# A change to a kernel

A Trainium2 kernel in raw Bass. Each change is traced through the code before it is run; then its result is given, and at the end why.

## The inputs

From the reference program:

~~~python
kernel_name = 'mk_seq_preln_d1_jaxref_r4_938cf9'
~~~

The reference program's inputs, by name, type and shape:

~~~text
L0_attn_hidden_states: float32 [8, 512, 512]
L0_attn_wq_a: float32 [384, 512]
L0_attn_q_norm_w: float32 [384]
L0_attn_wq_b: float32 [3072, 384]
L0_attn_wkv_a: float32 [192, 512]
L0_attn_kv_norm_w: float32 [128]
L0_attn_wkv_b: float32 [4096, 128]
L0_attn_wo: float32 [512, 2048]
L0_ffn_gate_w: float32 [512, 1536]
L0_ffn_up_w: float32 [512, 1536]
L0_ffn_down_w: float32 [1536, 512]
L0_ffn_gate_scale: float32 [1536]
L0_ffn_up_scale: float32 [1536]
L0_ffn_down_scale: float32 [512]
~~~

## The kernel

This version passes the check below. Parts that the changes do not touch are left out, as marked.

~~~python
from contextlib import ExitStack
import concourse.bass as bass
import numpy as np
from concourse import mybir
F32 = mybir.dt.float32
F16 = mybir.dt.float16
F8 = mybir.dt.float8e4
I32 = mybir.dt.int32
U16 = mybir.dt.uint16
ALU = mybir.AluOpType
ACT = mybir.ActivationFunctionType
AX_X = mybir.AxisListType.X
P = 128
B, S, H = 8, 512, 512
NH = 16
QL, KL = 384, 128
DN, DR, DV = 128, 64, 128
DQK = DN + DR
FF = 1536
NT = S // P
NK = H // P
# ... lines 22 to 24 left out
EPS_LN = 1e-5
EPS_RMS = 1e-6
XS = 2.0**6
# ... lines 28 to 37 left out
PROJ = 1.0 / (XS * WS)
# ... lines 39 to 54 left out
B_PLAIN = 2
N_DUO = NH // 2 - 1
HB = H // 2
# ... lines 58 to 70 left out
RSQRT_OPS = 9
RMS_N = RSQRT_OPS
def build(nc, x, w_a, w_pe, w_nope, w_k, w_v, w_o, norm_cols, kv_norm_row, w_ffn,
          gate_scale, up_scale, down_scale, ident_d, cos_d, sin_d, out):
    ctx = ExitStack()
    with ctx:
        def sb(name, shape, dt):
            return ctx.enter_context(nc.sbuf_tensor(name, shape, dt))
        def sem(name):
            return ctx.enter_context(nc.semaphore(name))
        WA = sb("WA", [P, 2, NK, QL + KL + DR], F16)
        WAB = sb("WAB", [P, 2, NH, QL], F16)
        WPE = sb("WPE", [P, 2, NQ, NH * DR], F16)
        WVO = sb("WVO", [P, NH, 2, H], F16)
        WFF = sb("WFF", [P, 3 * NK * FF], F16)
        W3 = WFF[:, :].rearrange("p (c w k f) -> p c w k f", c=NF, w=3, k=NK)
        WG, WU, WD = W3[:, :, 0], W3[:, :, 1], WFF[:, :].rearrange("p (c w d) -> p c w d", c=NF, w=3)[:, :, 2]
        ident = sb("ident", [P, P], F32)
        cosT = sb("cosT", [P, NT, HR], F32)
        sinT = sb("sinT", [P, NT, HR], F32)
        gsc = sb("gsc", [P, NF], F32)
        usc = sb("usc", [P, NF], F32)
        ncol = sb("ncol", [P, NQ + 1], F32)
        bn = sb("bn", [P, NT, 6], F32)
        mv = sb("mv", [P, NT, 2], F32)
        ss = sb("ss", [P, NT, 2], F32)
        rs_v = sb("rs_v", [P, 8], F32)
        rs_y = sb("rs_y", [P, 8], F32)
        rs_t = sb("rs_t", [P, 8], F32)
        rs_u = sb("rs_u", [P, 8], F32)
        rs_x = sb("rs_x", [P, NT], F32)
        rs_s = sb("rs_s", [P, NT, 2], F32)
        mx = sb("mx", [P, NT], F32)
        shift = sb("shift", [P, NT], F32)
        esum = sb("esum", [P, 2, NT], F32)
        dsum = sb("dsum", [P, NT], F32)
        rden = sb("rden", [P, NT], F32)
# ... lines 108 to 113 stand in the diff
            size = {F32: 4, F16: 2, F8: 1, U16: 2}[dt]
            n = int(np.prod(shape))
            assert at % 4 == 0 and n * size % 4 == 0 and at + n * size <= ARENA_B, (at, shape)
            v = arena[:, at // 4:(at + n * size) // 4]
            if dt is not F32:
                v = v.bitcast(dt)
            if len(shape) == 1:
                return v
            names = "abcde"[:len(shape)]
            return v.rearrange(f"p ({' '.join(names)}) -> p {' '.join(names)}",
                               **{c: s for c, s in zip(names, shape)})
        at = [0]
        def take(nbytes):
            a = at[0]
            at[0] += nbytes
# ... lines 129 to 133 left out
        XN2 = carve(o_pbuf, F32, NT, H)
        TH = carve(o_pbuf, F32, 2, S)
        GT = carve(o_pbuf + 4096, F32, 2, S)
        YT = carve(o_pbuf, F32, NT, H)
        FT = carve(o_pbuf + 8192, F32, 2, S)
        FU = carve(o_pbuf + 12288, F16, 4, 2, S)
        DSC = carve(o_pbuf + 20480, F32, H)
# ... lines 141 to 176 left out
        XHL = carve(o_pbuf + 8192, F16, 2, NT, H)
        XR = carve(o_xr, F32, NT, H)
        XN = carve(o_xn, F32, NT, H)
        XT1 = carve(o_xn, F16, 2, NT, NK, P)
        STG = carve(o_xt, F16, 2, NT, H)
        STG_FIRST = WFF[:, 3 * NK * FF - 2 * NT * H:].rearrange("p (a t h) -> p a t h", a=2, t=NT)
        assert at[0] <= ARENA_B, at[0]
# ... lines 184 to 189 left out
        assert 8 * n_blk == 2 * N_DUO * 2 * H
        T32 = carve(o_misc, F32, 4, HB)
        XE = carve(o_misc, F32, 2, HB)
        dsum_duo = sb("dsum_duo", [P, 2, NT], F32)
        rden_duo = sb("rden_duo", [P, 2, NT], F32)
# ... lines 195 to 200 left out
        o_gk = (3 * NK * FF - 2 * NT * H) // 2
        g_k = wff32[:, o_gk:o_gk + NH * KL].rearrange("p (h n) -> p h n", h=NH)
        g_kn = carve(o_qpe + 1024 + 4 * NH * KL, F32, KL)
        o_gv = (3 * NK * FF - 2 * NT * H) // 2 - NH * KL
# ... lines 205 to 234 left out
        TURN_STEPS = {7: (0, 0), 9: (1, 0), 11: (0, 1), 12: (1, 1)}
        def by_pool(b, i, t):
            return (b - B_PLAIN) * (2 * N_DUO + N_TWO) + (2 * i + t - 1 if i < N_TWO else i + N_TWO + 1)
        def by_act(b, i, t):
            return (b - B_PLAIN) * (6 * N_DUO - N_TWO) + (2 * i if i < N_TWO else 3 * i - N_TWO) + t + 1
        def halves_landed(b, i):
            return (b * (NH // 2) + i // 2) * 32
        def half_cols(half):
            return slice(2 * half * P, 2 * half * P + 2 * P)
        def any_bank(n):
            return SC[:, n, :] if n < 4 else bank[n - 4][:, :]
        s = {n: sem(n) for n in (
            "ld_id", "ld_const", "ld_ncol", "ld_a", "ld_pe", "ld_k", "ld_v", "ld_x", "ld_res", "ld_dsc",
# ... lines 248 to 254 stand in the diff
            "sp", "ex", "ph", "pl", "den", "rden", "ctp", "cth", "ctl", "outp", "outr",
            "gu", "th", "gt", "ft", "fh", "fl", "dn", "yt", "yo", "yv",
            "sq", "t_plain", "t_sum", "t_hi", "t_lo", "t_out", "dsn", "rdn", "nm", "nm3", "x_hi", "x_sum", "x_lo", "w_early", "w_late",
        )}
        f_ld = [sem(f"f_ld{i}") for i in range(2)]
        qt_t = [sem(f"qt_t{half}") for half in range(2)]
        q1_t = [sem(f"q1_t{i}") for i in range(2)]
        x_t = [[sem(f"x_t{p}{half}") for half in range(2)] for p in range(2)]
        p_t = [[sem(f"p_t{i}{h}") for h in range(2)] for i in range(2)]
        ld_x0 = [sem(f"ld_x0{t}") for t in range(NT)]
        ld_nope = [sem(f"ld_nope{q}") for q in range(4)]
        ld_o = [sem(f"ld_o{q}") for q in range(4)]
        class Chain:
            def __init__(self, eng, name, base):
                self.eng, self.sem, self.base, self.n = eng, s[name], base, 0
            def add(self, ins):
                self.n += 1
                ins.then_inc(self.sem, 1)
            def wait(self):
                self.eng.wait_ge(self.sem, self.base + self.n)
            def link(self, ins):
                self.add(ins)
                self.wait()
        def tile(t):
            return slice(t * P, (t + 1) * P)
# ... lines 280 to 325 left out
        def _(sp):
# ... lines 327 to 353 left out
            def prob_rows_hi(g, par, half):
                two = slice(2 * half, 2 * half + 2)
                sp.wait_ge(s["ph"], NT * g + 2 * half + 2)
                sp.sem_inc(s["turn"])
                sp.dma_start_transpose(PT[:, par, 0, two].rearrange("p t k q -> p (t k) q"),
                                       PH[:, par, two, :].rearrange("p t k -> p (t k)")).then_inc(p_t[par][half], 16)
            def prob_rows_lo(g, par, half):
                two = slice(2 * half, 2 * half + 2)
                sp.wait_ge(s["pl"], 2 * g + half + 1)
                sp.sem_inc(s["turn"])
                sp.dma_start_transpose(PT[:, par, 1, two].rearrange("p t k q -> p (t k) q"),
                                       PL[:, par, two, :].rearrange("p t k -> p (t k)")).then_inc(p_t[par][half], 16)
# ... lines 366 to 401 left out
            def next_input(b):
                sp.wait_ge(s["qkv"], (b + 1) * 2 * NT)
# ... lines 404 to 406 left out
                for half in range(2):
                    two = slice(2 * half, 2 * half + 2)
                    sp.dma_start(XN[:, two], xb[bass.ds(b + 1, 1), :, two].rearrange("a p t d -> (a p) t d")).then_inc(
                        s["ld_x"], 16)
            def turn_input(b, p, stg):
                sp.wait_ge(s["xs"], (b + 1) * 2 * NT)
                for half in range(2):
                    two = slice(2 * half, 2 * half + 2)
                    sp.sem_inc(s["turn"])
                    sp.dma_start_transpose(XT1[:, p, two].rearrange("p t k q -> p (t k) q"),
                                           stg[:, p, two, :].rearrange("p t h -> p (t h)")).then_inc(s["xt1"], 16)
            def turn_input_part(b, p, half):
                two = slice(2 * half, 2 * half + 2)
                sp.wait_ge(s["xs"], b * 2 * NT + 4 + 2 * p + 4 * half - 2 * p * half)
                sp.sem_inc(s["turn"])
                sp.dma_start_transpose(XT1[:, p, two].rearrange("p t k q -> p (t k) q"),
                                       STG[:, p, two, :].rearrange("p t h -> p (t h)")).then_inc(s["xt1"], 16)
            def turn_rows(b, half):
                two = slice(2 * half, 2 * half + 2)
                for p, made in enumerate(("xth", "xtl")):
                    sp.wait_ge(s[made], (b + 1) * NT + 2 * half + 2)
                    sp.sem_inc(s["turn"])
                    sp.dma_start_transpose(XTT[:, p, two].rearrange("p t k q -> p (t k) q"),
                                           XHL[:, p, two, :].rearrange("p t h -> p (t h)")).then_inc(x_t[p][half], 16)
            def query_rows(a, half):
                two = slice(2 * half, 2 * half + 2)
                for p, made in enumerate(("qsh", "qsl")):
                    sp.wait_ge(s[made], a * NT + 2 * half + 2)
                    sp.sem_inc(s["turn"])
                    sp.dma_start_transpose(QT[:, p, two].rearrange("p t k q -> p (t k) q"),
                                           query_halves(a)[:, p, two, :].rearrange("p t n -> p (t n)")).then_inc(qt_t[half], 16)
# ... lines 438 to 467 left out
            def batch(b, last, first=False, plain=False, ahead=True):
                base = b * NH
                stg = STG_FIRST if first else STG
                for i in range(NH):
# ... lines 472 to 489 left out
                    if i == (0 if plain else 1) and not first:
                        sp.wait_ge(s["stored"], b * (16 * NT))
                        sp.dma_start(XR, xb[bass.ds(b, 1)].rearrange("a p t d -> (a p) t d")).then_inc(s["ld_res"], 16)
# ... lines 493 to 506 left out
                sp.dma_start(DSC, down_scale.rearrange("(a d) -> a d", a=1).broadcast_to((P, H))).then_inc(s["ld_dsc"], 16)
# ... lines 508 to 510 left out
                if first:
                    sp.wait_ge(s["qkv"], 2 * 2 * NT)
# ... lines 513 to 533 left out
                for t in range(NT):
# ... lines 535 to 538 left out
                    sp.dma_start(ob[bass.ds(b, 1), :, t].rearrange("a p d -> (a p) d"), XR[:, t]).then_inc(s["stored"], 16)
# ... lines 540 to 550 left out
            sp.dma_start(XR, x[0].rearrange("(t p) d -> p t d", p=P)).then_inc(s["ld_res"], 16)
# ... lines 552 to 566 left out
        def _(pe):
# ... lines 568 to 595 left out
            def x_transposes(u, t, src):
                pe.wait_ge(s["xn"], u * NT + t + 1)
                for k in range(NK):
                    m = pe.transpose(SC[:, t, tile(k)], src[:, t, tile(k)], ident[:])
                m.then_inc(s["xtp"], 1)
            def latent(which, t, setup=False, a=None):
                xt = (lambda p, k: XT[:, p, k, tile(t)]) if setup else (lambda p, k: XT1[:, p, t, k, :])
                c0, c1 = (0, QL) if which == "q" else (QL, NA)
                dst = latent_banks(setup, a)[which][t][:, 0:c1 - c0]
                for k in range(NK):
                    m = mul3(pe, dst, lambda p: xt(p, k), lambda p: WA[:, p, k, c0:c1], k == 0, k == NK - 1)
                m.then_inc(s["qkv"], 1)
            def first_latent():
                dst = latent_banks(True)["q"][0][:, 0:QL]
                pe.wait_ge(s["w_hi"], N_A)
                pe.wait_ge(s["xth"], 1)
                for p, q in ((0, 0), (0, 1), (1, 0)):
                    if q == 1:
                        pe.wait_ge(s["w_lo"], N_A)
                    if p == 1:
                        pe.wait_ge(s["xtl"], 1)
# ... lines 617 to 619 left out
                m.then_inc(s["qkv"], 1)
            def setup_latents():
                first_latent()
                for t in range(1, NT):
                    pe.wait_ge(s["xth"], t + 1)
                    pe.wait_ge(s["xtl"], t + 1)
# ... lines 626 to 713 left out
            def values_by_halves(b, par, dsts, ready=(), halves=range(2)):
                for half in halves:
# ... lines 716 to 718 left out
                    cols, two = slice(2 * half * P, 2 * half * P + 2 * P), slice(2 * half, 2 * half + 2)
# ... lines 720 to 853 left out
            def attention(b, last, first):
# ... lines 855 to 896 left out
                pe.wait_ge(s["xt1"], (b + 1) * 64)
# ... lines 898 to 941 left out
            def ffn(b, last, first):
# ... lines 943 to 1030 left out
                elif first:
                    for t in range(NT):
                        if t == 2:
                            pe.wait_ge(s["outr"], (b + 1) * (NH * NT))
                            latent("k", 3, a=b + 1)
                        pe.wait_ge(s["lat"], (b + 1) * (2 * NT) + (2, 3, 5, 6)[t])
                        x_transposes(u, t, XN2)
# ... lines 1038 to 1041 left out
                for c in range(1, NF):
# ... lines 1043 to 1048 left out
                    elif c >= 2 and not (last and c == NF - 1):
# ... lines 1050 to 1077 left out
        def _(act):
            def absorbed_hi(m):
                act.wait_ge(s["ab_psum"], m + 1)
                _, _, src, dst, scale = ab_step(m)
                act.activation(dst(0), by_head(src), ACT.Copy, scale=scale).then_inc(s["w_hi"], 1)
            def absorbed_copy(m):
# ... lines 1084 to 1087 left out
                act.activation(WST[:, m % 4, :], src, ACT.Copy, scale=scale).then_inc(s["ab_cp"], 1)
            def absorbed_first_halves(m):
                act.wait_ge(s["ab_cp"], m - N_AB_FIRST + 1)
                act.activation(ab_step(m)[3](0), by_head(WST[:, m % 4, :]), ACT.Copy).then_inc(s["ab_hi"], 1)
            def absorbed_both(m):
                act.wait_ge(s["ab_psum"], m + 1)
                _, _, src, dst, scale = ab_step(m)
                act.activation(dst(0), by_head(src), ACT.Copy, scale=scale).then_inc(s["ab_hi"], 1)
                absorbed_copy(m)
            def output_hi(h):
                act.wait_ge(s["vo_psum"], h + 1)
                src, dst, scale = vo_step(h)
                act.activation(dst(0), src, ACT.Copy, scale=scale).then_inc(s["w_hi"], 1)
            def round_half(c):
# ... lines 1102 to 1107 left out
                act.activation(f_b8[q], f_ring[q], ACT.Copy, scale=0.5, saturate=False).then_inc(s["f_b"], 1)
            def round_rest(c):
                k, q = c % 2, f_set(c)
                act.wait_ge(s["f_a"], c + 1)
                act.activation(WFF[:, c * FC:(c + 1) * FC], f_a8[q], ACT.Copy).then_inc(s["f_aw"], 1)
                act.wait_ge(s["f_b"], c + 1)
                if c >= 2:
                    act.wait_ge(s["f_free"], c - 1)
                act.activation(f_b16[k], f_b8[q], ACT.Copy, scale=2.0).then_inc(s["f_bw"], 1)
            def x_hi(u, tiles=range(NT)):
                for t in tiles:
                    act.wait_ge(s["xtp"], (u if u < 2 else 2) * NT + t + 1)
                    act.activation(XT[:, 0, :, tile(t)], SC[:, t, :].rearrange("p (k n) -> p k n", k=NK), ACT.Copy,
                                   scale=XS).then_inc(s["xth"], 1)
# ... lines 1122 to 1129 stand in the diff
                src = latent_banks(setup, a)[which][t]
                act.wait_ge(s["qkv"], a * (2 * NT) + (i + 1))
                if not (setup and i == 0):
                    act.wait_ge(s["ssq"], a * (2 * NT) + i)
                col = 0 if which == "q" else 1
                act.activation(JUNK[:, 0:n], src[:, 0:n], ACT.Square, scale=float(PROJ / np.sqrt(n)),
                               accum_out=ss[:, t, col:col + 1]).then_inc(s["ssq"], 1)
                act.activation(raw, src[:, 0:QL if which == "q" else KL + DR], ACT.Copy).then_inc(s["lat"], 1)
            def kv_hi(a):
                if isinstance(a, int) and a == 0:
                    act.wait_ge(s["set_chain"], 2 * RMS_N)
                for t in range(NT):
                    m = act.activation(KV[:, 0, t, :], KN[:, t, :], ACT.Copy, scale=rs_s[:, t, 1:2])
                m.then_inc(s["kvh"], 1)
            def queries_hi(a, t):
                if isinstance(a, int) and a == 0:
                    act.wait_ge(s["set_chain"], RMS_N)
                elif t == 0:
                    act.wait_ge(s["rms_chain"], a * RMS_N)
                act.activation(query_halves(a)[:, 0, t, :], QN[:, t, :], ACT.Copy, scale=rs_s[:, t, 0:1]).then_inc(s["qsh"], 1)
            def kpe_hi(a):
                act.wait_ge(s["kr"], a + 1)
                for half in range(2):
                    act.activation(KPN[:, :, half * DR:(half + 1) * DR], KR, ACT.Copy).then_inc(s["kph"], 1)
            def rot_hi(a, n):
                half, t = n // NT, n % NT
                act.wait_ge(s["rot"], a * 2 * N_ROT + 2 * n + 2)
                act.activation(QPE[:, half * 8:half * 8 + 8, t, DR * (t % 2):DR * (t % 2) + DR],
                               rot_buf(a, n).rearrange("p (h d) -> p h d", h=NH // 2), ACT.Copy).then_inc(s["qpeh"], 1)
# ... lines 1159 to 1185 left out
            def qa_hi(g, par):
                act.wait_ge(s["qap"], g + 1)
                act.activation(QA[:, par, 0, :], BQ[:, :], ACT.Copy, scale=QDOWN).then_inc(s["qah"], 1)
            def probs(g, par, first, landed=None, context_of=None):
                for t in range(NT):
                    if t == NT - 1 and context_of is not None:
                        context_hi(*context_of)
                    act.wait_ge(s["shift"], NT * g + t + 1)
                    if not first and t % 2 == 0:
                        act.wait_ge(s["pl"], 2 * g - 1 + t // 2)
                    if landed is not None and t % 2 == 0:
                        act.wait_ge(p_t[par][t // 2], landed)
                    act.activation(P32[:, t, :], SC[:, t, :], ACT.Exp, scale=EXP_SCALE, bias=shift[:, t:t + 1],
                                   accum_out=esum[:, par, t:t + 1]).then_inc(s["ex"], 1)
                    act.activation(PH[:, par, t, :], SC[:, t, :], ACT.Exp, scale=EXP_SCALE,
                                   bias=shift[:, t:t + 1]).then_inc(s["ph"], 1)
            def probs_divided(b, i):
                g, par, n = b * NH + i, i % 2, (b - B_PLAIN) * (2 * N_DUO) + i
                for t in range(NT):
                    act.wait_ge(s["shift"], NT * g + t + 1)
                    if i > 1 and t % 2 == 0:
                        act.wait_ge(s["pl"], 2 * (b * NH + exps_free(i)) + 1 + t // 2)
                    act.activation(exps(i)[:, t, :], SC[:, t, :], ACT.Exp, scale=EXP_SCALE, bias=shift[:, t:t + 1],
# ... lines 1209 to 1211 left out
                for t in range(NT):
# ... lines 1213 to 1217 left out
                    if t == NT - 1 or t == NT - 2 and i < N_TWO:
                        act.wait_ge(s["nm3"], by_pool(b, i, t))
                        act.activation(PH[:, par, t, :], exps(i)[:, t, :], ACT.Copy).then_inc(s["ph"], 1)
                    else:
                        act.activation(PH[:, par, t, :], exps(i)[:, t, :], ACT.Copy,
# ... lines 1223 to 1236 left out
            def sum_hi(j):
# ... lines 1238 to 1240 left out
                act.activation(WVO[:, 2 * j].rearrange("p a n -> p (a n)"), T32.rearrange("p m n -> p (m n)"),
                               ACT.Copy).then_inc(s["t_hi"], 1)
            def context_hi(b, i):
                j = i // 2
                act.wait_ge(s["cth"], b * N_CT + i + 1)
                if i % 2 == 0:
                    act.wait_ge(s["outp"], b * (NH * NT) + max(0, 8 * j - 8))
                    act.activation(XP[j % 2][:, 0, X_E1], BC[:, 0:HB], ACT.Copy, scale=1.0 / NS).then_inc(s["x_hi"], 1)
# ... lines 1249 to 1252 left out
            def context_half_hi(b, half, banks=VBANK_END[1], n0=NH):
# ... lines 1254 to 1257 left out
                act.activation(CT[:, 0, cols], banks[half][:, cols], ACT.Copy, scale=CS).then_inc(s["cth"], 1)
            def squares(b, t, made):
# ... lines 1260 to 1262 left out
                act.activation(XN2[:, t, :], XR[:, t, :], ACT.Square, scale=-float(H), bias=row_sum[:, t:t + 1],
                               accum_out=row_sq[:, t:t + 1]).then_inc(s["sq"], 1)
            def next_rows_hi(b, t):
                act.wait_ge(s["x32"], b * NT + t + 1)
# ... lines 1267 to 1269 left out
                else:
                    act.wait_ge(s["xs"], b * 2 * NT + 2 * t)
                act.activation(STG[:, 0, t, :], XN[:, t, :], ACT.Copy).then_inc(s["xs"], 1)
            def attention(b, last, first, plain):
# ... lines 1274 to 1288 left out
                elif plain:
# ... lines 1290 to 1302 left out
                elif plain:
# ... lines 1304 to 1315 left out
                for k in range(2):
# ... lines 1317 to 1329 left out
                    if not last:
                        latent(b + 1, k)
# ... lines 1332 to 1334 left out
                elif plain:
# ... lines 1336 to 1347 left out
                latent(b + 1, 2)
                if not plain:
                    context_half_hi(b, 0, VBANK_LATE, NH - 1)
                    context_half_hi(b, 1, VBANK_LATE, NH - 1)
                for t in range(NT):
                    squares(b, t, (b * NH + NH - 1) * NT + t + 1)
                if first:
                    for i in range(3, 2 * NT - 2):
                        latent(b + 1, i)
                    x_hi(b + 1, (0, 1))
                    latent(b + 1, 2 * NT - 2)
                    x_hi(b + 1, (2, 3))
                    latent(b + 1, 2 * NT - 1)
                    return
                latent(b + 1, 3)
# ... lines 1363 to 1371 stand in the diff
                def tanh(c):
                    par = c % 2
                    act.wait_ge(s["gu"], 2 * (b * NF + c) + 1)
                    act.activation(TH[:, par, :], GBANK(c)[:, :], ACT.Tanh, scale=gsc[:, c:c + 1]).then_inc(s["th"], 1)
                def fused_hi(c):
                    act.wait_ge(s["ft"], b * NF + c + 1)
                    if c >= 4:
                        act.wait_ge(s["dn"], b * (NF - 1 + NT) + c - 3)
                    act.activation(FU[:, c % 4, 0, :], FT[:, c % 2, :], ACT.Copy).then_inc(s["fh"], 1)
                def small_work(c):
                    if c in (2, 3):
                        queries_hi(b + 1, 2 * c - 4)
                        queries_hi(b + 1, 2 * c - 3)
                    if c == 4:
                        kv_hi(b + 1)
                for c in range(NF):
# ... lines 1388 to 1395 left out
                    if chunk is not None:
# ... lines 1397 to 1407 left out
                    if chunk is not None:
# ... lines 1409 to 1416 left out
            for k in range(N_A):
                act.activation(WA[:, 0, k, :], g_a[:, k, :], ACT.Copy, scale=WS).then_inc(s["w_hi"], 1)
            x_hi(0)
            def rope_weights_hi(j):
                act.activation(WPE[:, 0, j, :], g_pe[:, j, :], ACT.Copy,
                               scale=ncol[:, j:j + 1]).then_inc(s["w_hi"], 1)
            for i in range(3):
                latent(0, i, True)
# ... lines 1425 to 1427 left out
            for i in range(3, 6):
                latent(0, i, True)
            queries_hi(0, 0)
            queries_hi(0, 1)
            latent(0, 6, True)
            queries_hi(0, 2)
            queries_hi(0, 3)
            latent(0, 7, True)
# ... lines 1436 to 1445 left out
        def _(dve):
            def split_lo(dst, src, scale, hi):
                return dve.scalar_tensor_tensor(out=dst, in0=src, scalar=scale, in1=hi, op0=ALU.mult, op1=ALU.subtract)
            def weights_lo(n, src, dst, scale):
                dve.wait_ge(s["w_hi"], n + 1)
                split_lo(dst(1), src, scale, dst(0)).then_inc(s["w_lo"], 1)
            def round_chunk(c):
                k, q = c % 2, f_set(c)
                dve.wait_ge(f_ld[k], 16 * (c // 2) + 16)
                if c >= 2:
                    dve.wait_ge(s["f_aw"], c - 1)
                dve.tensor_scalar(f_a8[q], f_ring[q], 240.0, -240.0, ALU.min, ALU.max,
                                  saturate=False).then_inc(s["f_a"], 1)
            def clip_chunk(c):
                k = c % 2
                dve.wait_ge(s["f_bw"], c + 1)
                if c >= 1:
                    dve.wait_ge(s["f_free"], c)
                dve.tensor_scalar(f_clip, f_b16[k], 240.0, -240.0, ALU.min, ALU.max).then_inc(s["f_clip"], 1)
            def join_chunk(c):
# ... lines 1466 to 1480 stand in the diff
                    elif k == 0:
                        link(dve.tensor_scalar(as_v(ve), v, eps, None, ALU.add))
                    elif k == 1:
                        link(dve.tensor_scalar(y.bitcast(I32), ve.bitcast(I32), -0.5, float(RSQRT_MAGIC), ALU.mult,
                                                  ALU.add))
                    elif k in (2, 6):
                        link(dve.tensor_tensor(t, y, y, ALU.mult))
                    elif k == 3:
                        link(dve.scalar_tensor_tensor(out=t, in0=t, scalar=third, in1=ve, op0=ALU.mult, op1=ALU.mult))
                    elif k == 4:
                        link(dve.scalar_tensor_tensor(out=u, in0=t, scalar=-1.25 * scale / third, in1=t, op0=ALU.add,
                                                         op1=ALU.mult))
                    elif k == 5:
                        link(dve.scalar_tensor_tensor(out=y, in0=u, scalar=1.875 * scale, in1=y, op0=ALU.add,
                                                         op1=ALU.mult))
                    elif k == 7:
                        link(dve.scalar_tensor_tensor(out=t, in0=t, scalar=-0.5 / scale ** 2, in1=ve, op0=ALU.mult,
                                                         op1=ALU.mult))
                    else:
                        link(dve.scalar_tensor_tensor(out=y if out is None else out, in0=as_v(t) if out is not None else t,
                                                         scalar=1.5, in1=as_v(y) if out is not None else y, op0=ALU.add,
                                                         op1=ALU.mult))
            LN_N = 9 + RSQRT_OPS
            LN2_N = 1 + RSQRT_OPS
            LN3_N = 1 + 2 * RSQRT_OPS
# ... lines 1506 to 1508 left out
            def setup_stats():
                ch = Chain(dve, "ln_chain", 0)
                for t in range(NT):
                    dve.wait_ge(ld_x0[t], 16)
                    ch.add(dve.bn_stats(bn[:, t, :], XN[:, t, :]))
                ch.wait()
                ch.add(dve.memset(rs_t[:, 0:NT], 0.0))
                for t in range(NT):
                    ch.add(dve.bn_aggr(mv[:, t, :], bn[:, t, :]))
                ch.wait()
                rsqrt(ch, mv[:, :, 1], NT, EPS_LN)
                assert ch.n == LN_N
            def layer_norm(dst, src, tiles=range(NT)):
                for t in tiles:
                    dve.tensor_scalar(dst[:, t, :], src[:, t, :], mv[:, t, 0:1], rs_y[:, t:t + 1], ALU.subtract,
                                      ALU.mult).then_inc(s["xn"], 1)
            def x_lo(u, tiles=range(NT)):
                for t in tiles:
                    dve.wait_ge(s["xth"], u * NT + t + 1)
# ... lines 1528 to 1535 stand in the diff
                ch = Chain(dve, "ln1_chain", b * LN1_N + done)
                if part < 2:
                    dve.wait_ge(s["ld_x"], b * 32 + 32)
                    for k in (2 * part, 2 * part + 1):
                        ch.add(dve.bn_stats(bn[:, k, :], XN[:, k, :]))
                    ch.wait()
                elif part == 2:
                    ch.add(dve.memset(rs_t[:, 0:NT], 0.0))
                    for k in range(NT):
                        ch.add(dve.bn_aggr(mv[:, k, :], bn[:, k, :]))
                    ch.wait()
                else:
                    rsqrt(ch, mv[:, :, 1], NT, EPS_LN, range(0, 6) if part == 3 else range(6, RSQRT_OPS), out=rs_x[:],
                          scale=XS)
                assert done + ch.n == (2, 4, 9, 15, LN1_N)[part]
            def next_rows(b, t):
                if t == 0:
                    dve.wait_ge(s["ln1_chain"], (b + 1) * LN1_N)
                dve.tensor_scalar(XN[:, t, :], XN[:, t, :], mv[:, t, 0:1], rs_x[:, t:t + 1], ALU.subtract,
                                  ALU.mult).then_inc(s["x32"], 1)
            def latents_norm(a, part):
                first, end = ((0, 3), (3, 6), (6, RSQRT_OPS))[part]
                if first == 0:
                    dve.wait_ge(s["ssq"], (a + 1) * 2 * NT)
                ch = Chain(dve, "rms_chain", (a - 1) * RMS_N + first)
                rsqrt(ch, ss[:, :, :], 2 * NT, EPS_RMS, range(first, end), out=rs_s[:, :, :], scale=QS * PROJ)
                if end == RSQRT_OPS:
                    assert first + ch.n == RMS_N
                    dve.wait_ge(s["lat"], (a + 1) * 2 * NT)
            def setup_roots(col, first=0, end=RSQRT_OPS):
                if first == 0:
                    dve.wait_ge(s["ssq"], (col + 1) * NT)
                ch = Chain(dve, "set_chain", col * RMS_N + first)
                rsqrt(ch, ss[:, :, col], NT, EPS_RMS, range(first, end), at=col * NT, out=rs_s[:, :, col],
                      scale=QS * PROJ)
                if end == RSQRT_OPS:
                    dve.wait_ge(s["lat"], (col + 1) * NT)
            def keys_lo(a):
                dve.wait_ge(s["kvh"], a + 1)
                for t in range(NT):
                    m = split_lo(KV[:, 1, t, :], KN[:, t, :], rs_s[:, t, 1:2], KV[:, 0, t, :])
                m.then_inc(s["kvl"], 1)
            def queries_lo(a, t):
                dve.wait_ge(s["qsh"], a * NT + t + 1)
                split_lo(query_halves(a)[:, 1, t, :], QN[:, t, :], rs_s[:, t, 0:1], query_halves(a)[:, 0, t, :]).then_inc(s["qsl"], 1)
            def rot_products(a, n, src):
# ... lines 1582 to 1585 left out
                pair = src.rearrange("p (h d two) -> p h d two", d=HR, two=2)
                for m, tab in enumerate((cosT, sinT)):
                    r = dve.tensor_tensor(
                        TRG[:, n % 2, m].rearrange("p (h d two) -> p h d two", d=HR, two=2), pair,
                        tab[:, t, :].unsqueeze(1).unsqueeze(3).broadcast_to((P, NH // 2, HR, 2)), ALU.mult)
                r.then_inc(s["rot4"], 1)
            def rot_lo(a, n):
                half, t = n // NT, n % NT
                heads = slice(half * 8, half * 8 + 8)
                dve.wait_ge(s["qpeh"], a * N_ROT + n + 1)
                hi, lo = (slice(DR * o, DR * o + DR) for o in (t % 2, 1 - t % 2))
                dve.tensor_tensor(QPE[:, heads, t, lo], rot_buf(a, n).rearrange("p (h d) -> p h d", h=NH // 2),
                                  QPE[:, heads, t, hi], ALU.subtract).then_inc(s["qpel"], 1)
# ... lines 1599 to 1630 left out
            def qa_lo(g, par):
                dve.wait_ge(s["qah"], g + 1)
                split_lo(QA[:, par, 1, :], BQ[:, :], QDOWN, QA[:, par, 0, :]).then_inc(s["qal"], 1)
            def maxima(g):
                for t in range(NT):
# ... lines 1636 to 1638 left out
                    dve.tensor_scalar(shift[:, t:t + 1], mx[:, t:t + 1], -EXP_SCALE, LN_BOOST, ALU.mult,
                                      ALU.add).then_inc(s["shift"], 1)
            def sums_of_head(g, par, to=rden):
                dve.wait_ge(s["ex"], NT * g + NT)
                dve.tensor_scalar(dsum[:], esum[:, par, :], KS * VS * CS, None, ALU.mult).then_inc(s["den"], 1)
# ... lines 1644 to 1648 left out
            def context(n, cols, src=BC, hi=True):
                if hi:
                    dve.wait_ge(s["ctp"], n + 1)
                    dve.tensor_scalar(CT[:, 0, cols], src[:, cols], CS, None, ALU.mult).then_inc(s["cth"], 1)
                dve.wait_ge(s["cth"], n + 1)
                split_lo(CT[:, 1, cols], src[:, cols], CS, CT[:, 0, cols]).then_inc(s["ctl"], 1)
            def add_out(g, t, banks=OBANK, by=rden, sums=None):
                done = g * NT if g < B_PLAIN * NH else order_of_head(g // NH, g % NH)
                if t == 0:
                    dve.wait_ge(s["rden"], sums_done(g))
                    if g >= B_PLAIN * NH:
                        dve.wait_ge(s["outr"], done)
                dve.wait_ge(s["outp"], done + t + 1)
                dve.scalar_tensor_tensor(out=XR[:, t, :], in0=banks[t], scalar=by[:, t:t + 1],
                                         in1=XR[:, t, :], op0=ALU.mult, op1=ALU.add, accum_out=sums).then_inc(s["outr"], 1)
            def reciprocals(b, i, halves=range(2)):
                g, par = b * NH + i, i % 2
                for half in halves:
                    two = slice(2 * half, 2 * half + 2)
                    dve.wait_ge(s["ex"], NT * g + 2 * half + 2)
                    for t in (2 * half, 2 * half + 1):
                        dve.tensor_scalar(dsum_duo[:, par, t:t + 1], esum[:, par, t:t + 1], 1.0 / NS, None,
                                          ALU.mult).then_inc(s["dsn"], 1)
                    dve.wait_ge(s["dsn"], ((b - B_PLAIN) * (2 * N_DUO) + i) * 4 + 2 * half + 2)
                    dve.reciprocal(rden_duo[:, par, two], dsum_duo[:, par, two]).then_inc(s["rdn"], 1)
            def context_rows(b, i):
# ... lines 1675 to 1682 left out
                dve.tensor_scalar(x, BC[:, :].rearrange("p (m n) -> p m n", m=2), 1.0 / NS, None,
                                  ALU.mult).then_inc(s["cth"], 1)
            def context_lo(b, i):
# ... lines 1686 to 1691 left out
                else:
                    split_lo(XP[j % 2][:, 1, X_E1], BC[:, 0:HB], 1.0 / NS, XP[j % 2][:, 0, X_E1]).then_inc(s["ctl"], 1)
# ... lines 1694 to 1703 left out
            def add_to(k, bank):
                _, i, n = ADDS[k]
                to = XR[:, 2 * i:2 * i + 2, n * HB:(n + 1) * HB]
                dve.scalar_tensor_tensor(out=to, in0=bank[:, :].rearrange("p (t n) -> p t n", t=2),
                                         scalar=1.0 / (KS * VS), in1=to, op0=ALU.mult, op1=ALU.add).then_inc(s["outr"], 1)
            def add_last(b, k, done):
                add_late(b, k, 10 if k in (4, 5) else k + 1, done)
            def add_late(b, k, made, done):
                dve.wait_ge(s["outp"], order_of_duo(b, N_DUO - 1) + made)
                dve.wait_ge(s["outr"], order_of_duo(b, N_DUO - 1) + done)
# ... lines 1714 to 1798 left out
            def end_of_attention(b):
                g, u, n = b * NH + NH - 1, b + 1, b * N_CT + NH - 1
                cols = [slice(2 * half * P, 2 * half * P + 2 * P) for half in range(2)]
                ch = Chain(dve, "ln_chain", norms_done(b))
# ... lines 1803 to 1811 left out
                def norm(half):
                    two = (2 * half, 2 * half + 1)
# ... lines 1814 to 1816 left out
                    dve.wait_ge(s["sq"], b * NT + 2 * half + 2)
                    ch.wait()
# ... lines 1819 to 1855 left out
            def last_of_attention(b, first):
# ... lines 1857 to 1870 left out
                if b < B_PLAIN:
                    context(n - 2, slice(0, S))
# ... lines 1873 to 1885 left out
                context(n - 1, slice(0, S), BQ)
# ... lines 1887 to 1893 left out
                half_context = lambda half: context(n + half, slice(2 * half * P, 2 * half * P + 2 * P),
                                                    (VBANK_LAST if b < B_PLAIN else VBANK_LATE)[half], b < B_PLAIN)
                if b >= B_PLAIN:
                    duo_adds(b, N_DUO - 1, (0, 1, 2, 3))
                    half_context(0)
                    for k, done in ((6, 4), (7, 4), (4, 6), (5, 4)):
                        add_late(b, k, 8 if k in (4, 5) else k - 1, done)
# ... lines 1901 to 1903 left out
                    half_context(1)
                ch = Chain(dve, "ln_chain", norms_done(b))
                for t in range(NT):
                    add_out(g, t, OBANK if b < B_PLAIN else OBANK_LATE, sums=row_sum[:, t:t + 1])
                def means():
                    dve.wait_ge(s["outr"], g * NT + NT)
                    ch.add(dve.tensor_scalar(mv[:, :, 0], row_sum[:], 1.0 / H, None, ALU.mult))
                if first:
                    means()
                    dve.wait_ge(s["sq"], NT)
                    ch.wait()
                    rsqrt(ch, row_sq[:], NT, EPS_LN, of=1.0 / H ** 3)
                    assert ch.n == LN2_N
# ... lines 1917 to 1931 stand in the diff
                x_rows_lo(b, 3)
            def ffn(b, last, first):
                def tile_step(c):
                    n, par = b * NF + c, c % 2
                    dve.wait_ge(s["th"], n + 1)
                    dve.scalar_tensor_tensor(out=GT[:, par, :], in0=TH[:, par, :], scalar=1.0, in1=GBANK(c)[:, :],
                                             op0=ALU.add, op1=ALU.mult).then_inc(s["gt"], 1)
                    dve.wait_ge(s["gt"], n + 1)
                    dve.wait_ge(s["gu"], 2 * n + 2)
                    if c >= 2:
                        dve.wait_ge(s["fl"], n - 1)
                    dve.scalar_tensor_tensor(out=FT[:, par, :], in0=UBANK(c)[:, :], scalar=usc[:, c:c + 1],
                                             in1=GT[:, par, :], op0=ALU.mult, op1=ALU.mult).then_inc(s["ft"], 1)
                for c in range(NF):
                    made = ffn_made(c) if first else None
                    chunk = ffn_chunk(c) if first else None
                    if made is not None:
                        clip_chunk(made)
                    if chunk is not None and c != 2:
                        round_chunk(chunk)
                    if made is not None:
                        join_chunk(made)
                    tile_step(c)
                    if chunk is not None and c == 2:
# ... lines 1956 to 1981 left out
                for t in range(NT):
                    dve.wait_ge(s["dn"], b * (NF - 1 + NT) + NF - 1 + t + 1)
                    dve.scalar_tensor_tensor(out=YT[:, t], in0=SC[:, t, :], scalar=1.0 / FS, in1=DSC, op0=ALU.mult,
                                             op1=ALU.mult).then_inc(s["yt"], 1)
                    if last and t >= 2:
                        dve.wait_ge(s["yt"], b * NT + t + 1)
                        dve.tensor_tensor(XR[:, t, :], XR[:, t, :], YT[:, t], ALU.add).then_inc(s["yv"], 1)
# ... lines 1989 to 1998 left out
            layer_norm(XN, XN)
            dve.wait_ge(s["ld_ncol"], 16)
            cc = Chain(dve, "c_cols", 0)
            cc.add(dve.tensor_scalar(ncol[:, 0:NQ], ncol[:, 0:NQ], WS, None, ALU.mult))
            cc.add(dve.tensor_scalar(ncol[:, NQ:NQ + 1], ncol[:, NQ:NQ + 1], VS, None, ALU.mult))
# ... lines 2004 to 2007 left out
            cc.add(dve.scalar_tensor_tensor(out=usc[:], in0=usc[:], scalar=FS / (2 * XS * XS), in1=gsc[:],
                                            op0=ALU.mult, op1=ALU.mult))
            cc.wait()
            cc.link(dve.tensor_scalar(gsc[:], gsc[:], 0.5 / XS, None, ALU.mult))
# ... lines 2012 to 2017 left out
        def _(pool):
            def rotate(a, n):
# ... lines 2020 to 2022 left out
                rq = rot_buf(a, n).rearrange("p (n two) -> p n two", two=2)
# ... lines 2024 to 2026 left out
            def keys_rotate(a):
# ... lines 2028 to 2033 left out
                kc.wait()
# ... lines 2035 to 2037 left out
                kc.wait()
# ... lines 2039 to 2044 left out
            def head(g, par, halves=range(2)):
                for half in halves:
                    two = slice(2 * half, 2 * half + 2)
# ... lines 2048 to 2061 left out
            def next_norm(b, t, stg):
                n = b * 2 * NT + 2 * t
                if t == 0:
                    pool.wait_ge(s["ln1_chain"], (b + 1) * (9 + RSQRT_OPS))
                    pool.sem_inc(s["turn"])
                pool.tensor_scalar(XN[:, t, :], XN[:, t, :], mv[:, t, 0:1], rs_x[:, t:t + 1], ALU.subtract,
                                   ALU.mult).then_inc(s["x32"], 1)
                pool.wait_ge(s["x32"], b * NT + t + 1)
                pool.sem_inc(s["turn"])
                pool.tensor_copy(stg[:, 0, t, :], XN[:, t, :]).then_inc(s["xs"], 1)
                pool.wait_ge(s["xs"], n + 1)
                pool.tensor_tensor(stg[:, 1, t, :], XN[:, t, :], stg[:, 0, t, :], ALU.subtract).then_inc(s["xs"], 1)
            def next_rows_lo(b, t):
                pool.wait_ge(s["x32"], b * NT + t + 1)
                pool.wait_ge(s["xs"], b * 2 * NT + 2 * t + 1)
                pool.tensor_tensor(STG[:, 1, t, :], XN[:, t, :], STG[:, 0, t, :], ALU.subtract).then_inc(s["xs"], 1)
# ... lines 2078 to 2106 left out
            def head_divided(b, i):
# ... lines 2108 to 2110 left out
                for t in (NT - 2, NT - 1) if i < N_TWO else (NT - 1,):
                    pool.tensor_tensor(exps(i)[:, t, :], exps(i)[:, t, :], rden_duo[:, par, t:t + 1].broadcast_to((P, S)),
                                       ALU.mult).then_inc(s["nm3"], 1)
# ... lines 2114 to 2117 left out
                for half in range(2):
                    two = slice(2 * half, 2 * half + 2)
# ... lines 2120 to 2129 left out
            def rotated_halves(a, n):
                half, t = n // NT, n % NT
                heads = slice(half * 8, half * 8 + 8)
                hi, lo = (slice(DR * o, DR * o + DR) for o in (t % 2, 1 - t % 2))
# ... lines 2134 to 2136 left out
                pool.tensor_copy(QPE[:, heads, t, hi], raw).then_inc(s["qpeh"], 1)
                pool.wait_ge(s["qpeh"], a * N_ROT + n + 1)
                pool.tensor_tensor(QPE[:, heads, t, lo], raw, QPE[:, heads, t, hi], ALU.subtract).then_inc(s["qpel"], 1)
# ... lines 2140 to 2202 left out
            def ffn(b, last, first):
# ... lines 2204 to 2216 left out
                for t in range(2 if last else NT):
                    pool.wait_ge(s["yt"], b * NT + t + 1)
                    pool.tensor_tensor(XR[:, t, :], XR[:, t, :], YT[:, t], ALU.add).then_inc(s["yo"], 1)
# ... lines 2220 to 2223 left out
            pool.tensor_tensor(g_k, g_k, g_kn.unsqueeze(1).broadcast_to((P, NH, KL)), ALU.mult).then_inc(s["k_scaled"], 1)
# ... lines 2225 to 2284 left out
~~~

## The check

Each version is built for the chip and then run in the instruction-level simulator with its race detector on. The run must end, and the outputs must be finite and agree with the reference within bounds. A version can fail by a data race, a semaphore race, a deadlock, NaN or inf, wrong values, a read of memory that it has not written, or a refusal by the build. The simulator fills memory that was never written with NaN and refuses most reads of bytes that still belong to an earlier tile. The race detector takes semaphore waits and drains, with what follows from them, as order. Queue order serves between TensorE's matmuls and transposes, except in the row-tile case below; on another engine it does not order a compute instruction's write after an earlier compute instruction's read, whatever the distance. It also counts as data races, when nothing orders them, two engines on one PSUM bank and 32-partition quadrant, reads included; two matmuls from different row tiles of one tiling mode into one bank and quadrant; and two Pool instructions in which different Q7 cores both read or both write the same 16 partitions, the cores being counted from each operand's start partition. A wait on an engine's compute instruction covers its earlier compute instructions. Most reads of SBUF or PSUM bytes last written under another tensor's name are refused, padding included.

## Change 1, to the kernel above

~~~diff
--- before.py
+++ after.py
@@ -108,6 +108,7 @@
         rden_end = sb("rden_end", [P, NT], F32)
         row_sum = sb("row_sum", [P, NT], F32)
         row_sq = sb("row_sq", [P, NT], F32)
+        rs_n = sb("rs_n", [P, NT], F32)
         ARENA_B = 109056
         arena = sb("arena", [P, ARENA_B // 4], F32)
         def carve(at, dt, *shape):
@@ -248,7 +249,7 @@
             "stored", "turn", "c_cols", "k_scaled", "ab_psum", "vo_psum", "w_hi", "w_lo", "ab_cp", "ab_hi", "ab_lo",
             "f_a", "f_aw", "f_b", "f_bw", "f_clip", "f_diff", "f_free",
             "ln_chain", "set_chain", "rms_chain", "k_chain",
-            "ln1_chain", "x32", "xs", "xt1", "xn", "xtp", "xth", "xtl", "qkv", "ssq",
+            "ln1_chain", "x32", "xs", "xt1", "xn", "nb", "xtp", "xth", "xtl", "qkv", "ssq",
             "kvh", "kvl", "qsh", "qsl", "kt_t", "kr", "kph", "kpl",
             "qpp", "rot4", "rot", "qpeh", "qpel",
             "lat", "qap", "qah", "qal", "mxr", "shift",
@@ -1122,8 +1123,9 @@
             def x_rows_hi(b, t):
                 if t == 0:
                     act.wait_ge(s["ctp"], (b + 1) * N_CT)
-                act.wait_ge(s["xn"], (b + 1) * NT + t + 1)
-                act.activation(XHL[:, 0, t, :], XN2[:, t, :], ACT.Copy, scale=XS).then_inc(s["xth"], 1)
+                act.wait_ge(s["nb"], (b - 1) * 2 + t // 2 + 1)
+                act.activation(XHL[:, 0, t, :], XR[:, t, :], ACT.Identity, scale=rs_y[:, t:t + 1],
+                               bias=rs_n[:, t:t + 1]).then_inc(s["xth"], 1)
             def latent(a, i, setup=False):
                 which, t = latents_order(setup)[i]
                 n, raw = (QL, QN[:, t, :]) if which == "q" else (KL, KRAW[:, t, :])
@@ -1363,9 +1365,9 @@
                 x_rows_hi(b, 0)
                 x_rows_hi(b, 1)
                 latent(b + 1, 4)
-                latent(b + 1, 5)
                 x_rows_hi(b, 2)
                 x_rows_hi(b, 3)
+                latent(b + 1, 5)
                 latent(b + 1, 6)
                 latent(b + 1, 7)
             def ffn(b, last, first):
@@ -1466,15 +1468,17 @@
                 k = c % 2
                 dve.wait_ge(s["f_clip"], c + 1)
                 dve.tensor_tensor(f_clip, f_b16[k], f_clip, ALU.subtract).then_inc(s["f_diff"], 1)
-            def rsqrt(ch, v, n, eps, ops=range(RSQRT_OPS), at=0, out=None, scale=1.0, of=None, within=None):
+            def rsqrt(ch, v, n, eps, ops=range(RSQRT_OPS), at=0, out=None, scale=1.0, of=None, within=None, alone=True):
                 ve, y, t, u = rs_v[:, at:at + n], rs_y[:, at:at + n], rs_t[:, at:at + n], rs_u[:, at:at + n]
                 as_v = (lambda a: a.rearrange("p (a b) -> p a b", a=v.shape[1])) if len(v.shape) == 3 else lambda a: a
                 third = float(np.sqrt(0.375 * scale))
                 def link(ins):
                     ch.add(ins)
+                    done = ch.n
                     if within is not None and k in within:
                         within[k]()
-                    ch.wait()
+                    if alone:
+                        dve.wait_ge(ch.sem, ch.base + done)
                 for k in ops:
                     if k == 0 and of is not None:
                         link(dve.tensor_scalar(as_v(ve), v, of, eps, ALU.mult, ALU.add))
@@ -1528,8 +1532,9 @@
                     split_lo(XT[:, 1, :, tile(t)], SC[:, t, :].rearrange("p (k n) -> p k n", k=NK), XS,
                              XT[:, 0, :, tile(t)]).then_inc(s["xtl"], 1)
             def x_rows_lo(b, t):
+                dve.wait_ge(s["xn"], (b + 1) * NT + t + 1)
                 dve.wait_ge(s["xth"], (b + 1) * NT + t + 1)
-                split_lo(XHL[:, 1, t, :], XN2[:, t, :], XS, XHL[:, 0, t, :]).then_inc(s["xtl"], 1)
+                split_lo(XHL[:, 1, t, :], XN2[:, t, :], 1.0, XHL[:, 0, t, :]).then_inc(s["xtl"], 1)
             LN1_N = 9 + RSQRT_OPS
             def next_norm(b, part):
                 done = (0, 2, 4, 9, 15)[part]
@@ -1917,15 +1922,29 @@
                     layer_norm(XN2, XR)
                     x_lo(u)
                     return
-                lo, hi = row_sq[:, 0:2], row_sq[:, 2:4]
+                front, rear = row_sq[:, 0:2], row_sq[:, 2:4]
+                def rear_step(k, alone=False, within=None):
+                    if k == 0:
+                        dve.wait_ge(s["sq"], b * NT + NT)
+                    elif k <= 3:
+                        dve.wait_ge(ch.sem, ch.base + (9, 11, 13)[k - 1])
+                    rsqrt(ch, rear, 2, EPS_LN, range(k, k + 1), at=2, scale=XS, of=1.0 / H ** 3, alone=alone,
+                          within=None if within is None else {k: within})
+                def shift(two):
+                    dve.scalar_tensor_tensor(out=rs_n[:, two], in0=mv[:, two, 0], scalar=-1.0, in1=rs_y[:, two],
+                                             op0=ALU.mult, op1=ALU.mult).then_inc(s["nb"], 1)
                 dve.wait_ge(s["sq"], b * NT + 2)
-                rsqrt(ch, lo, 2, EPS_LN, range(0, 1), of=1.0 / H ** 3)
-                means()
-                rsqrt(ch, lo, 2, EPS_LN, range(1, RSQRT_OPS), of=1.0 / H ** 3)
-                layer_norm(XN2, XR, (0, 1))
-                dve.wait_ge(s["sq"], b * NT + NT)
-                rsqrt(ch, hi, 2, EPS_LN, at=2, of=1.0 / H ** 3,
-                      within={1: lambda: x_rows_lo(b, 0), 3: lambda: x_rows_lo(b, 1)})
+                rsqrt(ch, front, 2, EPS_LN, scale=XS, of=1.0 / H ** 3,
+                      within={0: means, 6: lambda: rear_step(0), 7: lambda: rear_step(1), 8: lambda: rear_step(2)})
+                shift(slice(0, 2))
+                ch.wait()
+                rear_step(3, True, lambda: layer_norm(XN2, XR, (0,)))
+                rear_step(4, True, lambda: layer_norm(XN2, XR, (1,)))
+                rear_step(5, True)
+                rear_step(6, True, lambda: x_rows_lo(b, 0))
+                rear_step(7, True, lambda: x_rows_lo(b, 1))
+                rear_step(8, True)
+                shift(slice(2, 4))
                 assert ch.n == LN3_N
                 layer_norm(XN2, XR, (2, 3))
                 x_rows_lo(b, 2)
~~~

### Trace

1. The hunks, in order.
- New SBUF tensor `rs_n`, [P, 4] fp32, 16 bytes per partition.
- New semaphore `nb`.
- `x_rows_hi`: waits on `nb` instead of `xn`, reads `XR`, `rs_y`, `rs_n` instead of `XN2`, and uses Identity with pointer scale and bias.
- ACT attention tail: `latent(b + 1, 5)` moves behind `x_rows_hi(b, 2)` and `(b, 3)`.
- `rsqrt`: `link` waits for its own count `done`; new flag `alone`.
- `x_rows_lo`: extra wait on `xn`, scale 1.0 instead of XS.
- `last_of_attention`: front and rear roots interleaved on `ln_chain`, with `rs_y` scaled by XS and a helper `shift` that writes `rs_n`.

2. Space. Printed large tensors: WA 9216, WAB 24576, WPE 12288, WVO 32768, WFF 36864, arena 109056, ident 512, cos and sin 1024, which is 226304 bytes. gsc and usc add 96, ncol 16, bn 96, mv and ss 64, four rs buffers 128, rs_x 16, rs_s 32, the six score buffers 112, and rden_end, row_sum, row_sq, dsum_duo, rden_duo 112. The sum is 226976. Against 224 KiB = 229376, 2400 bytes remain before the new 16, even if padded to 32, and before the DMA-descriptor scratch is taken off. Some declarations are left out, so the exact total cannot be formed, but nothing printed exceeds the limit. One more semaphore against the 256 on the core, of which some are reserved, likewise shows no overflow.

3. Chain counts, non-first batch, relative to `ch.base`. Front op 0 is 1; `within[0]` runs `means`, 2; the wait is for 1. Front ops 1 to 5 are 3 to 7, each waited. Front op 6 is 8, then `rear_step(0)` adds 9; the wait is for 8. Front op 7 is 10; `rear_step(1)` waits 9, adds 11; the wait is for 10. Front op 8 is 12; `rear_step(2)` waits 11, adds 13; the wait is for 12. `ch.wait()` takes 13, `rear_step(3)` waits 13 again and adds 14; steps 4 to 8 add 15 to 19. `LN3_N = 1 + 2 * RSQRT_OPS` is 19, so the assert holds and the next base is unchanged.

4. Does a wait such as base+1, with `means` already queued, accept the wrong increment? Every `ln_chain` increment here comes from VectorE, whose queue the Trainium skill calls strict FIFO, and the check lets a wait on an instruction cover the engine's earlier ones. Each value therefore names one instruction. The rear operands also line up: op 1 reads `rs_v[:, 2:4]` after 9, op 2 reads `rs_y[:, 2:4]` after 11, op 3 reads `rs_t[:, 2:4]` after 13. Front slots are 0:2, so the interleaved ops touch no common bytes.

5. Closures. `k` inside `link` belongs to its own `rsqrt` call, so a nested rear call does not disturb the front loop. In `rear_step(3, True, ...)`, `{k: within}` has key 3 and the range is `range(3, 4)`; it fires once. The local `def shift(two)` hides the tensor `shift` only inside `last_of_attention`; `maxima` is a sibling function and still finds the tensor. No printed line of `last_of_attention` uses the tensor.

6. Scale. With `scale=XS`, `third**2` is 0.375*XS, op 4 gives 0.375*XS*w*w - 1.25*XS*w, and op 5 makes `y` XS times the root; op 7 divides by scale squared, and op 8 keeps XS. So `XN2` is now XS times the normalized row, and `rs_n` is -mean*XS/sigma. The hi value is XR*rs_y + rs_n, the same number up to fp32 rounding, and `x_rows_lo` subtracts it from `XN2` times 1.0. Is the old unscaled `XN2` read elsewhere? The printed PE reader `x_transposes(u, t, XN2)` is under `elif first`, and that branch still calls `rsqrt` with scale 1 before `layer_norm(XN2, XR)` and `return`. `end_of_attention` has its own roots, partly left out. The values agree.

7. Operand legality. ACTIVATE computes func(scale*in + bias) with `[P,1]` pointer operands, as the Trainium skill states on the ScalarE page. `rs_y[:, t:t+1]` and `rs_n[:, t:t+1]` are fp32 SBUF columns, as `bias=shift[:, t:t+1]` already is. The `shift` instruction takes [P,2] from `mv[:, two, 0]` with a step and `rs_y[:, two]`, all starting at partition 0.

8. Do the ACT reads see finished data? For t = 0, 1 with b = 1 the wait is `nb` >= 1; for t = 2, 3 it is 2; for b = 6 it is 11 and 12. Each non-first, non-last batch increments twice. The first `shift` follows the wait for front op 8, and `means` (2) is covered. `means` waits `outr` >= g*NT + NT, so all four tiles of `XR` are final. The second `shift` follows `rear_step(8, True)`, which waits 19. Both `rs_n` halves are written before they are read.

9. Are those bytes rewritten too early? `x_rows_lo(b, t)` waits `xth` >= (b+1)*NT + t + 1, and tiles 2 and 3 close the function, so VectorE has seen all four ACT reads before any later `rs_y`, `rs_n` or `mv` write. Pool's `XR += YT` waits on `yt`, a VectorE increment issued after that. During the front reads the rear ops write only columns 2:4.

10. VectorE read after write through `XN2`: ACT no longer vouches for it. `dve.wait_ge(s["xn"], (b + 1) * NT + t + 1)` is the added wait, and `layer_norm` runs tiles 0, 1, then 2, 3, so the count names the right tile. Tiles 2 and 3 overwrite the squares' output after `sq` >= b*NT + NT in `rear_step(0)`; tiles 0 and 1 after b*NT + 2.

11. ACT writes `XHL` (o_pbuf+8192) earlier than before. The `ctp` wait at t = 0 is kept: all contexts done means the probability transposes have landed. Between the first `shift` and the old `xn` point, VectorE's only added arena accesses are `XN2` rows, at o_pbuf to o_pbuf+8192, and the `XR` rows that `layer_norm` reads, neither of which meets `XHL`.

12. Deadlock. ACT does `x_rows_hi` 0, 1, latent 4, `x_rows_hi` 2, 3. VectorE blocks in rear steps 6 and 7 on `xth` for tiles 0 and 1 only, which precede latent 4 on ACT. `x_rows_hi(b, 2)` then needs `nb` 2, which comes after those. `squares` precede everything, so `sq` is met. No cycle appears in the printed lines.

13. Latent 5 now trails tile 3. Its own waits, `qkv` and `ssq`, keep their order since latents still go 4, 5, 6, 7. Could PE reuse its PSUM bank on the strength of `xth` alone? The PE guards after attention in this path are left out. The first batch's printed guard uses `lat` explicitly, and latents 6 and 7 already trailed the rows. This stays unsettled without a failure shown.

14. Other users of `rsqrt` with `within` (possibly in `end_of_attention`) now wait for their own op only; the next link's count includes whatever was added. The lines are left out.

15. Weighing. No fault follows from the printed lines. The riskiest new access is ACT's read of `XR`, `rs_y` and `rs_n` in place of `XN2`; it is closed in front by `act.wait_ge(s["nb"], (b - 1) * 2 + t // 2 + 1)` and behind by the `xth` wait in `x_rows_lo`. The remaining doubt is the moved latent 5, which would show as a PSUM race. A pass is expected.

Verdict before the run: it passes the check (chance of passing: 80 in 100).

### Result

The version passed the check. It also gave the right result on a Trainium2 chip.

## Why change 1 passed

A near version failed with a data race:

~~~text
RaceCondition: Single-core race (core 0)
READ(rs_v) without proper synchronization with prior op WRITE(rs_v) which is DVE instruction #862, but this READ is only synchronized with DVE instructions through #861.
Prior Instruction I-20931 : DVE TensorScalarPtr wait:S[sq]>=8 out=[dt.float32@rs_v_set+2:[[8, 128], [1, 2]]] in=[dt.float32@row_sq_set+2:[[4, 128], [1, 2]], 0.000000007450580596923828, 0.00001] op0=AluOpType.mult reverse0=False op1=AluOpType.add reverse1=False apply_transpose=False is_tensor_scalar_addr=False is_scalar_tensor_tensor=False is_tensor_tensor_scan=False negate_second_output=False  update:S[ln_chain]++1
[cut]
~~~

From that version to this one:

~~~diff
--- before.py
+++ after.py
@@ -1533,4 +1533,5 @@
                              XT[:, 0, :, tile(t)]).then_inc(s["xtl"], 1)
             def x_rows_lo(b, t):
+                dve.wait_ge(s["xn"], (b + 1) * NT + t + 1)
                 dve.wait_ge(s["xth"], (b + 1) * NT + t + 1)
                 split_lo(XHL[:, 1, t, :], XN2[:, t, :], 1.0, XHL[:, 0, t, :]).then_inc(s["xtl"], 1)
@@ -1926,4 +1927,6 @@
                     if k == 0:
                         dve.wait_ge(s["sq"], b * NT + NT)
+                    elif k <= 3:
+                        dve.wait_ge(ch.sem, ch.base + (9, 11, 13)[k - 1])
                     rsqrt(ch, rear, 2, EPS_LN, range(k, k + 1), at=2, scale=XS, of=1.0 / H ** 3, alone=alone,
                           within=None if within is None else {k: within})
~~~

The easiest place to break is the rear root sequence, woven into the front one with `alone=False`. Steps 0, 1 and 2 then skip the wait inside `link`, and the front waits lag: after `rear_step(0)` adds count 9, front op 6 waits only for 8. Front op 7 is 10, and rear op 1, count 11, reads `rs_v[:, 2:4]` that count 9 wrote.

The line that keeps it right is `dve.wait_ge(ch.sem, ch.base + (9, 11, 13)[k - 1])`. Rear op 1 waits for 9; rear op 2 waits for 11 before it reads `rs_y`, where front op 7's wait reaches only 10. For step 3 the preceding `ch.wait()` already takes 13.

The near version lacked that line. It also lacked the `xn` wait of step 10, about which the message says nothing. Its message names the write, #862: output `rs_v_set+2`, wait `S[sq]>=8`, which is `rear_step(0)` at b = 1. The read was ordered only through #861; the reader is not named, but before `ch.wait()` only rear op 1 reads those columns.

Deciding rule: the check takes semaphore waits and drains as order, so VectorE's queue order does not cover a read after write. The Trainium skill measured stale reads on trn2 between consecutive VectorE instructions, and found that one intervening instruction removes them; front op 7 stands between the write and the read here, so it is not shown that the chip would have read stale data. The passing version also gave the right result on the chip.

The trace in hindsight. The forecast was right. Step 4 decided it: "op 1 reads `rs_v[:, 2:4]` after 9", resting on step 3's counts, which recount correctly up to 19. Step 15 ranked the `nb` reads as riskiest, while the near version broke at the chain waits.

Step 2 is false in "the six score buffers 112": `mx`, `shift`, `esum`, `dsum` and `rden` are five, 96 bytes, so the sum should be 226960, which leaves 2416 bytes of the 224 KiB before the DMA-descriptor scratch is taken off.

Steps 12, 13 and 14 leaned on left-out lines, and step 2 on left-out sizes. For the simulator, the result settles space, deadlock, the PSUM bank behind the moved latent 5, and other users of `within`. The right result on the chip shows no harm in that run.

To carry over. When two dependent VectorE chains are interleaved on one semaphore and per-step waits are dropped, count for each step whether some wait before it reaches its own producer's value, not merely the neighbouring chain's.
